# A change to a kernel

A Trainium2 kernel in raw Bass. Each change is traced through the code before it is run; then its result is given, and at the end why.

## The inputs

The reference program's inputs, by name, type and shape:

~~~text
x: float32 [50000, 96]
src: int32 [25000]
dst: int32 [25000]
edge_attr_4: float32 [25000, 4]
L0_gnn_W: float32 [2, 96, 384]
L0_gnn_att_src: float32 [2, 4, 96]
L0_gnn_att_dst: float32 [2, 4, 96]
L0_gnn_bias: float32 [2, 96]
L0_gnn_gamma: float32 [2, 96]
L0_gnn_beta: float32 [2, 96]
L1_gnn_W: float32 [96, 96]
L1_gnn_att_src: float32 [4, 24]
L1_gnn_att_dst: float32 [4, 24]
L1_gnn_bias: float32 [96]
L1_gnn_gamma: float32 [96]
L1_gnn_beta: float32 [96]
L2_gnn_W1: float32 [96, 96]
L2_gnn_b1: float32 [96]
L2_gnn_W2: float32 [96, 96]
L2_gnn_b2: float32 [96]
L3_gnn_W_node: float32 [96, 96]
L3_gnn_b_node: float32 [96]
L3_gnn_g_node: float32 [96]
L3_gnn_beta_node: float32 [96]
L3_gnn_W_edge: float32 [4, 96]
L3_gnn_b_edge: float32 [96]
L3_gnn_g_edge: float32 [96]
L3_gnn_beta_edge: float32 [96]
L3_gnn_W_msg: float32 [288, 96]
L3_gnn_b_msg: float32 [96]
L3_gnn_g_msg: float32 [96]
L3_gnn_beta_msg: float32 [96]
~~~

## The kernel

This version passes the check below. Parts that the changes do not touch are left out, as marked.

~~~python
from contextlib import ExitStack
from dataclasses import dataclass
import concourse.bass as bass
from concourse import mybir
F32 = mybir.dt.float32
I32 = mybir.dt.int32
ALU = mybir.AluOpType
ACT = mybir.ActivationFunctionType
AX = mybir.AxisListType
N = 50000
E = 25000
D = 96
H = 4
DH = D // H
P = 125
NT = N // P
ET = E // P
K = 8
HALF = K // 2
NSTEP = NT // K
ESTEP = ET // K
ROW = D + 2 * H
# ... lines 23 to 29 stand in the diff
WIDE = ROW + 2 * D
NOWHERE = 1 << 20
BIG = 1.0e30
EPS = 1e-5
SLOPE = 0.2
def build(nc, A, out):
# ... lines 36 to 41 left out
        def at(self, count):
            return self.base + count
    def signal(name):
        if name not in signals:
            signals[name] = Signal(name)
        return signals[name]
    class Chain:
        def __init__(self, eng, sig, per, step=0):
            self.eng, self.sig, self.per, self.step, self.k = eng, sig, per, step, 0
        def link(self, ins):
            self.k += 1
            ins.then_inc(self.sig.sem, 1)
            self.eng.wait_ge(self.sig.sem, self.sig.at(self.per * self.step + self.k))
# ... lines 55 to 63 left out
    class Step:
# ... lines 65 to 72 left out
        def turn(self, R):
            return self.c // R if self.i is None else (self.U // R) * self.i + self.c // R
        def after(self, n):
            return self.c >= n
    def pipeline(eng, n, stages, U=2, woven=()):
# ... lines 78 to 101 left out
            beside(c, None, c)
    def dram(name, shape):
        return nc.dram_tensor(name, shape, F32, kind="Internal").ap()
    t_h0 = dram("t_h0", [N, ROW])
# ... lines 106 to 112 stand in the diff
    t_c2 = dram("t_c2", [N + ER, D])
    t_v = dram("t_v", [N + ER, D])
    e_h3 = dram("e_h3", [ER, D])
    e_q = dram("e_q", [E, D])
    d_nf = dram("d_nf", [N, AGG])
    e_rx = dram("e_rx", [ER, 2 * D])
# ... lines 119 to 125 stand in the diff
    def edge_rows(table, step, w=None, tiles=K):
        part = table if table.shape[0] == ER else table[N:N + ER, :]
        v = part.rearrange("(p t) d -> p t d", t=EP)[:, bass.ds(step * K, tiles), :]
        return v if w is None else v[:, :, 0:w] if isinstance(w, int) else v[:, :, w[0]:w[1]]
    def in_two(eng, out, in_, sig):
        for part in (slice(0, WHOLE), slice(WHOLE, P)):
            eng.dma_start(out[part], in_[part]).then_inc(sig.sem, 16)
    def row1(v):
        return v.rearrange("(a d) -> a d", a=1)
    def sbw(name, shape, dt=F32):
        return whole.enter_context(nc.sbuf_tensor(name, shape, dt))
# ... lines 137 to 140 left out
    out_idx = sbw("out_idx", [P, ET], I32)
    fix_idx = sbw("fix_idx", [P, 1], I32)
# ... lines 143 to 149 left out
    keep = sbw("keep", [P, EP])
    count = sbw("count", [P, EP])
    dinv = sbw("dinv", [P, EP])
    place = sbw("place", [P, ET])
# ... lines 154 to 159 left out
    GATHER = bass.IndirectOffsetOnAxis
    def prepare(last_f):
        with ExitStack() as ctx:
            def sb(name, shape, dt=F32):
                return ctx.enter_context(nc.sbuf_tensor(name, shape, dt))
# ... lines 165 to 175 left out
            turned = ctx.enter_context(nc.psum_tensor("turned", [P, 2, P], F32))
            s_ld, s_pool, s_nx = signal("load_a"), signal("pool_chain"), signal("load_b")
            s_dve, s_pe = signal("dve_chain"), signal("pe_done")
            block = ctx.enter_context(nc.Block())
            @block.sync
            def _(sp):
                sp.dma_start(src_idx[:, :], A["src"].rearrange("(p t) -> p t", t=ET)).then_inc(s_ld.sem, 16)
                sp.dma_start(dst_idx[:, :], A["dst"].rearrange("(p t) -> p t", t=ET)).then_inc(s_ld.sem, 16)
                sp.wait_ge(s_pool.sem, s_pool.at(1))
                sp.dma_start(next_i[0:P - 1, :],
                             A["dst"].rearrange("(p t) -> p t", t=ET)[1:P, 0:1],
                             allow_slow_non_contiguous=True).then_inc(s_nx.sem, 16)
# ... lines 188 to 203 left out
            def _(dve):
# ... lines 205 to 227 left out
                dve.wait_ge(s_pe.sem, s_pe.at(1))
# ... lines 229 to 236 left out
            def _(pe):
                pe.wait_ge(s_dve.sem, s_dve.at(14))
                pe.wait_ge(s_pool.sem, s_pool.at(3))
                pe.transpose(turned[:, 0, :], rep[:, 0, :], ident[0:P, 0:P])
                pe.transpose(turned[:, 1, :], rep[:, 1, :], ident[0:P, 0:P]).then_inc(s_pe.sem, 1)
# ... lines 242 to 245 left out
        s_pe.base += 1
    def places(last_f):
        with ExitStack() as ctx:
            def sb(name, shape, dt=F32):
                return ctx.enter_context(nc.sbuf_tensor(name, shape, dt))
            dst_f, one, own = sb("pl_dst", [P, ET]), sb("pl_one", [P, ET]), sb("pl_own", [P, ET])
# ... lines 252 to 258 stand in the diff
                                               signal("dev_ready"), signal("pos_cleared"))
            block = ctx.enter_context(nc.Block())
            @block.gpsimd
            def _(pool):
                pool.iota(own_i[:, :], pattern=[[1, ET]], base=N, channel_multiplier=EP).then_inc(s_pool.sem, 1)
# ... lines 264 to 271 stand in the diff
                c.link(dve.memset(zero[:, :], 0.0))
                dve.memset(keep[:, :], 0.0)
                dve.memset(count[:, :], 0.0)
# ... lines 275 to 282 left out
                c.link(dve.tensor_tensor(keep[:, 0:ET], last_f[:, :], ends_first[:, :], ALU.subtract))
                c.link(dve.tensor_reduce(keep[:, ET:ET + 1], ends_first[:, :], AX.X, ALU.add))
# ... lines 285 to 295 left out
                dve.wait_ge(s_pe.sem, s_pe.at(1))
# ... lines 297 to 301 left out
                dve.tensor_scalar(slot[:, 2:3], own[:, 0:1], float(ET - N), None, ALU.add)
                c.link(dve.tensor_scalar(slot[:, 1:2], slot[:, 0:1], -float(ET + 1), None, ALU.add))
                c.link(dve.tensor_tensor(slot[:, 3:4], slot[:, 1:2], keep[:, ET:ET + 1], ALU.mult))
# ... lines 305 to 307 left out
            def _(pe):
                pe.wait_ge(s_dve.sem, s_dve.at(5))
                pe.matmul(before[:, :], mask_f[:, :], count[:, ET - 1:ET], start=True, stop=True).then_inc(s_pe.sem, 1)
            @block.scalar
            def _(act):
                act.wait_ge(s_dve.sem, s_dve.at(16))
                nc.scalar.activation(dinv[:, :], dinv[:, :], ACT.Sqrt).then_inc(s_dev.sem, 1)
        s_dve.base += 21
# ... lines 316 to 322 stand in the diff
                                    in_offset=GATHER(ap=src_idx[:, t:t + 1], axis=0))\
                .then_inc(sig.sem, 16)
        pool.wait_ge(sig.sem, sig.at(16 * (hi - lo)))
    def indices():
        with ExitStack() as ctx:
            src_f = ctx.enter_context(nc.sbuf_tensor("in_src", [P, ET], F32))
            has = ctx.enter_context(nc.sbuf_tensor("in_has", [P, ET], F32))
            pos = ctx.enter_context(nc.sbuf_tensor("in_pos", [P, NT], F32))
            s_ld, s_dve = signal("load_a"), signal("dve_chain")
            block = ctx.enter_context(nc.Block())
            @block.sync
            def _(sp):
                sp.dma_start(pos[:, :], t_pos[0:N, :].rearrange("(p t) a -> p (t a)", t=NT)).then_inc(s_ld.sem, 16)
            @block.vector
            def _(dve):
                c = Chain(dve, s_dve, 4)
                c.link(dve.tensor_copy(src_f[:, :], src_idx[:, :]))
                dve.tensor_scalar(has[:, :], place[:, :], 0.0, None, ALU.is_gt)
                c.link(dve.tensor_tensor(place[:, :], place[:, :], src_f[:, :], ALU.subtract))
                c.link(dve.tensor_tensor(place[:, :], place[:, :], has[:, :], ALU.mult))
                c.link(dve.tensor_tensor(now_idx[:, :], place[:, :], src_f[:, :], ALU.add))
                c.done()
                dve.wait_ge(s_ld.sem, s_ld.at(16))
                dve.tensor_scalar(alone[:, :], pos[:, :], 0.0, None, ALU.is_equal)
# ... lines 347 to 361 left out
    def bn_coefficients(name, gram, n, gamma, beta, scale, shift, bias=None):
        with ExitStack() as ctx:
# ... lines 364 to 368 left out
            s_var, s_dev, s_pe = signal("var_ready"), signal("dev_ready"), signal("pe_done")
# ... lines 370 to 372 left out
            def _(sp):
                for k, v in [(0, gamma), (1, beta)] + ([(10, bias)] if bias is not None else []):
                    sp.dma_start(col[:, k:k + 1], v.rearrange("(d a) -> d a", a=1),
                                 allow_slow_non_contiguous=True).then_inc(s_ld.sem, 16)
            @block.vector
            def _(dve):
# ... lines 379 to 396 left out
                dve.wait_ge(s_pe.sem, s_pe.at(1))
# ... lines 398 to 401 left out
            def _(act):
                act.wait_ge(s_var.sem, s_var.at(1))
                nc.scalar.activation(col[:, 5:6], col[:, 5:6], ACT.Sqrt, bias=eps_col[0:D, :]).then_inc(s_dev.sem, 1)
            @block.tensor
            def _(pe):
                pe.wait_ge(s_dve.sem, s_dve.at(n_link - 2))
                pe.transpose(wide[:, 0, :], rep[:, 0, :], ident[0:D, 0:D])
                pe.transpose(wide[:, 1, :], rep[:, 1, :], ident[0:D, 0:D]).then_inc(s_pe.sem, 1)
# ... lines 410 to 424 left out
            def _(sp):
                sp.dma_start(w[:, :, :], W.rearrange("c (h d) -> c h d", h=heads)).then_inc(s_ld.sem, 16)
                sp.dma_start(a[:, 0, :, :], a_src.partition_broadcast(D)).then_inc(s_ld.sem, 16)
                sp.dma_start(a[:, 1, :, :], a_dst.partition_broadcast(D)).then_inc(s_ld.sem, 16)
# ... lines 429 to 452 left out
    def node_phase(name, kind, loads, stores, width, weights, gat=None, held=None, bias=None, gamma=None,
# ... lines 454 to 464 left out
        U = 8 if kind in ("first", "layer") or lone else 4
# ... lines 466 to 471 left out
        with ExitStack() as ctx:
            def sb(nm, shape, dt=F32):
                return ctx.enter_context(nc.sbuf_tensor(f"{name}_{nm}", shape, dt))
# ... lines 475 to 489 left out
            R_tmp = 8 if kind == "first" or kind == "layer" and edge else 4
# ... lines 491 to 497 left out
            if kind in ("layer", "gcn", "last"):
                R_mid = 8 if kind == "layer" and edge else 4
                mid = sb("mid", [P, R_mid, K, D])
# ... lines 501 to 508 stand in the diff
            s_in = [[signal(f"load_{c}{r}") for r in range(deeps[j])] for j, c in enumerate("abc"[:len(loads)])]
            s_out = [[signal(f"store_{c}{r}") for r in range(rings[j])] for j, c in enumerate("abcd"[:len(stores)])]
            s_w, s_set, s_front, s_pool = signal("weights"), signal("setup"), signal("front"), signal("pool_ready")
            s_var, s_dev, s_scale = signal("var_ready"), signal("dev_ready"), signal("scale_ready")
            s_var0, s_dev0, s_scale0 = signal("var0_ready"), signal("dev0_ready"), signal("scale0_ready")
            s_norm, s_h, s_tr, s_hT = signal("normed"), signal("h_ready"), signal("turned"), signal("hT_ready")
            s_mm, s_ev, s_ev2 = signal("product_ready"), signal("product_used"), signal("product_used2")
            s_dve, s_dve0, s_pc = signal("dve_chain"), signal("dve_chain0"), signal("pool_chain")
            s_hb, s_gram, s_affine = signal("h_bias"), signal("summed"), signal("affine_ready")
            s_dves, s_dves0 = signal("scale_chain"), signal("scale_chain0")
            used = {"first": s_h, "gat": s_h, "join": s_front, "layer": s_front, "gcn": s_front if lone else s_pool,
# ... lines 520 to 523 left out
            with nc.Block() as setup:
# ... lines 525 to 538 left out
                        sp.wait_ge(s_w.sem, s_w.at(16 * n_w))
                @setup.vector
                def _(dve):
                    dve.memset(hT[:, :, :, :], 1.0)
# ... lines 543 to 550 stand in the diff
            if gat is not None:
                gat_weights(name, wide, *gat)
            x_in = [t[:, :, :, 0:D] for t in ins]
            block = ctx.enter_context(nc.Block())
            def over(v):
                return v[:, :].unsqueeze(1).broadcast_to(W3)
            def dinv_of(t):
                return dinv[:, bass.ds(t.s * K, K)].unsqueeze(2).broadcast_to(W3)
            def aggr_of(t):
                return aggr[:, bass.ds(t.s * K, K), :]
# ... lines 561 to 566 left out
            def arrived(eng, t, which):
                for j in which:
                    sg = s_in[j][t.c % deeps[j]]
                    eng.wait_ge(sg.sem, sg.at(32 * (t.turn(deeps[j]) + 1)))
            def stored(eng, t, j):
                R = rings[j]
                if t.after(R):
                    eng.wait_ge(s_out[j][t.c % R].sem, s_out[j][t.c % R].at(32 * t.turn(R)))
            @block.sync
            def _(sp):
                def load(t, which, used):
                    R = deeps[which[0]]
# ... lines 579 to 581 left out
                    for j in which:
                        table, w = loads[j]
# ... lines 584 to 594 left out
                def store_h(t):
                    if kind == "last" and edge:
                        sp.wait_ge(s_h.sem, s_h.at(t.s + 1))
# ... lines 598 to 611 left out
                for sg in s_out:
                    for r, x in enumerate(sg):
                        sp.wait_ge(x.sem, x.at(32 * len(range(r, NS, len(sg)))))
                woven.sp_end(sp)
            @block.vector
            def _(dve):
                def stream_free(t):
                    stored(dve, t, 0)
                    if t.after(rings[0]):
                        dve.wait_ge(s_h.sem, s_h.at(t.s - rings[0] + 1))
                def front(t):
# ... lines 623 to 625 left out
                    if kind == "gat":
# ... lines 627 to 629 left out
                        dve.scalar_tensor_tensor(buf_h(t)[:, :, 0:D], held[:, bass.ds(t.s * K, K), :], 0.0,
                                                 buf_in(0, t), ALU.max, ALU.add).then_inc(s_h.sem, 1)
# ... lines 632 to 733 left out
            def _(act):
# ... lines 735 to 761 left out
                def relu(t):
                    act.wait_ge(s_front.sem, s_front.at(t.s + 1))
                    nc.scalar.activation(buf_h(t), buf_h(t), ACT.Relu).then_inc(s_h.sem, 1)
                def evacuate(t):
# ... lines 766 to 768 left out
                    nc.scalar.copy(hT[0:D, t.c % R_hT, :, :], pT[:, t.c % R_pT, :, 0:HALF * P]).then_inc(s_hT.sem, 1)
                def back(t):
# ... lines 771 to 778 left out
                    nc.scalar.copy(buf_out(1, t)[:, :, 0:ROW], pO[:, t.b, :, 0:ROW]).then_inc(s_ev2.sem, 1)
# ... lines 780 to 790 left out
            def _(pe):
                def turn(t):
                    pe.wait_ge(s_h.sem, s_h.at(t.s + 1))
                    if t.after(R_pT):
                        pe.wait_ge(s_hT.sem, s_hT.at(t.s + 1 - R_pT))
                    for k in range(K):
                        last = pe.transpose(pT[:, t.c % R_pT, k // HALF, (k % HALF) * P:(k % HALF + 1) * P],
                                            buf_h(t)[:, k, 0:D], ident[0:P, 0:P])
                    last.then_inc(s_tr.sem, 1)
# ... lines 800 to 822 left out
                if kind == "last" and lone:
                    gram_edge(pe, gram, zeros, True)
                both = [(N1, turn), (N1 + to_product, product)]
                pipeline(pe, NS, (both[::-1] if product_first else both)
                         + ([(B + 1, sums_of)] if kind == "last" else []), U)
                if kind == "last" and edge:
                    gram_edge(pe, gram, zeros, False)
# ... lines 830 to 847 stand in the diff
                @block.gpsimd
                def _(pool):
                    woven.pool(pool)
            else:
                @block.gpsimd
                def _(pool):
                    def batch_norm(t):
                        c = Chain(pool, s_pc, 1, t.s)
                        o = held[:, bass.ds(t.s * K, K), :]
                        c.link(pool.tensor_tensor(o, o, over(bn_s), ALU.mult))
                        pool.nop(nofuse=True)
                        pool.tensor_tensor(o, o, over(bn_t), ALU.add).then_inc(s_pool.sem, 1)
                    def add_bias(t):
                        pool.wait_ge(s_h.sem, s_h.at(t.s + 1))
# ... lines 862 to 886 left out
        for sg in s_in + s_out:
# ... lines 888 to 890 left out
        if normed:
            once += [s_var, s_dev, s_scale, s_dves]
            s_dve.base += {"first": 3, "join": 4, "layer": 3, "last": 4}[kind] * NS
# ... lines 894 to 899 left out
        if kind not in ("first", "gat"):
            once += [s_front]
        if kind != "first" and not lone:
            once += [s_pool]
        if kind in ("gat", "join", "layer") or edge:
            once += [s_pc]
        if kind == "last":
            once += [s_gram]
        if kind == "layer":
# ... lines 909 to 915 stand in the diff
            x.base += NS
        woven.count_up()
    def gram_step(pe, gram, x):
        for k in range(K):
            last = pe.matmul(gram, x[:, k, 0:D], x[:, k, 0:AGG], start=False, stop=False)
        return last
    def gram_edge(pe, gram, zeros, start):
        pe.matmul(gram, zeros[:, 0:D], zeros[:, :], start=start, stop=not start)
    def aggregate_phase(name, held, gram, lo, hi):
        with ExitStack() as ctx:
# ... lines 926 to 965 stand in the diff
                gram_edge(pe, gram, zeros, True)
                def add_up(t):
                    pe.wait_ge(s_h.sem, s_h.at(t.s + 1))
# ... lines 969 to 979 stand in the diff
        for idx, table, ring, w, sig in parts:
            for k in range(K):
                pool.indirect_dma_start(out=ring[:, k, 0:w], out_offset=None, in_=table,
                                        in_offset=GATHER(ap=idx[:, s * K + k:s * K + k + 1], axis=0))\
# ... lines 984 to 991 stand in the diff
            ins = dve.scalar_tensor_tensor(sums[:, b, k, :], prev, same[:, b, k:k + 1], msg[:, k, :],
                                           ALU.mult, ALU.add)
            if k < K - 1:
                chain.link(ins)
            else:
                ins.then_inc(s_m.sem, 1)
# ... lines 998 to 1007 stand in the diff
                pe.matmul(pc[:, :], mask_f[:, :], tail, start=True, stop=True).then_inc(s_pe.sem, 1)
            @block.vector
# ... lines 1010 to 1030 stand in the diff
            def sb(nm, shape):
                return ctx.enter_context(nc.sbuf_tensor(f"{name}_{nm}", shape, F32))
            fw, bw, den = sb("fw", [P, H, ET]), sb("bw", [P, H, ET]), sb("den", [P, H, ET])
            rep, cand = sb("rep", [P, 2, H, P]), sb("cand", [P, 2, H, P])
            ends, carry = sb("ends", [P, 2, H]), sb("carry", [P, 2, H])
            pen_f, pen_b = sb("pen_f", [P, ET]), sb("pen_b", [P, ET])
            turned = ctx.enter_context(nc.psum_tensor(f"{name}_turned", [P, 2, 512], F32))
            summed = ctx.enter_context(nc.psum_tensor(f"{name}_summed", [P, 2, H], F32))
            s_dve, s_pe, s_exp = signal("dve_chain"), signal("pe_done"), signal("act_done")
# ... lines 1040 to 1042 left out
            def _(dve):
# ... lines 1044 to 1059 left out
                dve.wait_ge(s_pe.sem, s_pe.at(1))
# ... lines 1061 to 1074 left out
                dve.wait_ge(s_pe.sem, s_pe.at(2))
# ... lines 1076 to 1084 left out
            def _(act):
                act.wait_ge(s_dve.sem, s_dve.at(9))
                nc.scalar.activation(e, e, ACT.Exp)
                nc.scalar.activation(e_self, e_self, ACT.Exp).then_inc(s_exp.sem, 1)
            @block.tensor
            def _(pe):
                pe.wait_ge(s_dve.sem, s_dve.at(3))
                for j in range(2):
                    for h in range(H):
                        last = pe.transpose(turned[:, j, h * P:(h + 1) * P], rep[:, j, h, :], ident[0:P, 0:P])
                last.then_inc(s_pe.sem, 1)
                pe.wait_ge(s_dve.sem, s_dve.at(11))
                pe.matmul(summed[:, 0, :], mask_f[:, :], ends[:, 0, :], start=True, stop=True)
                pe.matmul(summed[:, 1, :], mask_b[:, :], ends[:, 1, :], start=True, stop=True).then_inc(s_pe.sem, 1)
# ... lines 1099 to 1101 left out
    def gat_edges(name, table, W, with_mlp=False, with_term=False):
        with ExitStack() as outer:
            def sbo(nm, shape, dt=F32):
                return outer.enter_context(nc.sbuf_tensor(f"{name}_{nm}", shape, dt))
            zT = sbo("zT", [D, 2 * ESTEP, HALF * P])
            e, e_self, alpha = sbo("e", [P, H, ET]), sbo("es", [P, H, ET]), sbo("alpha", [P, H, ET])
            with ExitStack() as ctx:
                xs = ctx.enter_context(nc.sbuf_tensor(f"{name}_xs", [P, 2, K, ROW], F32))
                xd = ctx.enter_context(nc.sbuf_tensor(f"{name}_xd", [P, 2, K, ROW], F32))
                s_g = [[signal(f"gather_{c}{b}") for b in range(2)] for c in "ab"]
# ... lines 1112 to 1119 left out
                def _(pool):
                    for s in range(ESTEP):
                        b = s % 2
                        if s >= 2:
                            pool.wait_ge(s_used.sem, s_used.at(s - 1))
                        gather_step(pool, s, [(src_idx, table, xs[:, b], ROW, s_g[0][b]),
                                              (dst_idx, table, xd[:, b], ROW, s_g[1][b])])
                if mlp is not None:
                    @block.sync
                    def _(sp):
                        mlp.load(sp)
                if term is not None:
                    @block.sync
                    def _(sp):
                        term.load(sp)
                        pipeline(sp, ESTEP, [(1, term.store)])
                        term.stored(sp)
                @block.vector
                def _(dve):
# ... lines 1139 to 1142 left out
                    def body(s, b, q, first):
                        for sg in s_g:
                            dve.wait_ge(sg[b].sem, sg[b].at(16 * K * (q + 1)))
# ... lines 1146 to 1159 left out
                def _(pe):
                    def turn(t):
                        pe.wait_ge(s_used.sem, s_used.at(t.s + 1))
                        if t.after(2):
                            pe.wait_ge(s_hT.sem, s_hT.at(t.s - 1))
                        for k in range(K):
                            last = pe.transpose(pT[:, t.b, k // HALF, (k % HALF) * P:(k % HALF + 1) * P],
                                                zr[:, t.b, k, :], ident[0:P, 0:P])
                        last.then_inc(s_tr.sem, 1)
# ... lines 1169 to 1177 left out
                def _(act):
                    def keep(t):
                        act.wait_ge(s_tr.sem, s_tr.at(t.s + 1))
                        nc.scalar.copy(zT[:, bass.ds(2 * t.s, 2), :],
                                       pT[:, t.b, :, 0:HALF * P]).then_inc(s_hT.sem, 1)
# ... lines 1183 to 1186 left out
                    pipeline(act, ESTEP, [(0, keep)] + ([(0, mlp.features)] if mlp is not None else [])
# ... lines 1188 to 1195 left out
                term.count_up()
            for sg in s_g:
                sg[0].base += 16 * K * ((ESTEP + 1) // 2)
# ... lines 1199 to 1210 stand in the diff
                s_zc, s_tr, s_hT, s_mm = signal("h_ready"), signal("turned"), signal("hT_ready"), signal("product_ready")
                s_ev, s_w, s_al, s_part = signal("product_used"), signal("weights"), signal("front"), signal("normed")
                zc = sb("zc", [D, 2, 2, HALF * P])
                w = sb("w", [D, H * D])
                pY = ctx.enter_context(nc.psum_tensor(f"{name}_pY", [P, K, 512], F32))
# ... lines 1216 to 1218 left out
                def _(pool):
                    for s in range(ESTEP):
                        pool.wait_ge(s_m.sem, s_m.at(s + 1))
                        scatter_step(pool, sums[:, s % 2], s_sc[s % 2], s)
                    pool.wait_ge(s_sc[0].sem, s_sc[0].at(16 * K * ((ESTEP + 1) // 2)))
# ... lines 1224 to 1230 stand in the diff
                        at = bass.ds(t.s * K, K)
                        dve.tensor_copy(al[:, t.b, :, :], alpha[:, :, at].rearrange("p h k -> p k h"))
                        dve.tensor_copy(same[:, t.c % 4, :], same_f[:, at]).then_inc(s_al.sem, 1)
                    def one_sum(c, t, k):
                        if k == 0:
                            if t.after(1):
                                dve.wait_ge(s_m.sem, s_m.at(t.s))
                            if t.after(2):
# ... lines 1239 to 1241 left out
                        prev = sums[:, t.b, k - 1, :] if k else sums[:, 1 - t.b, K - 1, :]
                        ins = dve.scalar_tensor_tensor(sums[:, t.b, k, :], prev, same[:, t.c % 4, k:k + 1],
                                                       msg[:, t.b, k, :], ALU.mult, ALU.add)
# ... lines 1245 to 1284 left out
                def _(sp):
                    sp.dma_start(w[:, :], W).then_inc(s_w.sem, 16)
                @block.scalar
                def _(act):
                    act.wait_ge(s_set.sem, s_set.at(1))
                    def fetch(t):
                        if t.after(2):
                            act.wait_ge(s_mm.sem, s_mm.at(2 * (t.s - 1)))
                        nc.scalar.copy(zc[:, t.b], zT[:, bass.ds(2 * t.s, 2), :]).then_inc(s_zc.sem, 1)
# ... lines 1294 to 1345 left out
    def close_first(name, rows_, heads):
        with ExitStack() as ctx:
            pc = ctx.enter_context(nc.psum_tensor(f"{name}_pc", [P, D], F32))
            s_pe, s_dve = signal("pe_done"), signal("dve_chain")
            block = ctx.enter_context(nc.Block())
            @block.tensor
            def _(pe):
                pe.matmul(pc[:, :], mask_f[:, :], rows_[:, ET - 1, :], start=True, stop=True).then_inc(s_pe.sem, 1)
            @block.vector
            def _(dve):
                dve.tensor_reduce(rows_[:, ET, :], heads[:, :, :].rearrange("p k d -> p d k"), AX.X, ALU.add)\
                    .then_inc(s_dve.sem, 1)
                dve.wait_ge(s_dve.sem, s_dve.at(1))
                dve.wait_ge(s_pe.sem, s_pe.at(1))
                dve.tensor_tensor(rows_[:, ET, :], rows_[:, ET, :], pc[:, :], ALU.add)
        s_pe.base += 1
        s_dve.base += 1
    def gather_beside(ctx, name, table, rows_, heads):
        gate = ctx.enter_context(nc.sbuf_tensor(f"{name}_gate", [P, 2, K], F32))
        part = ctx.enter_context(nc.sbuf_tensor(f"{name}_part", [P, K, D], F32))
        s_g, s_run = [signal(f"gather_{c}{b}") for c in "ab" for b in range(2)], signal("run_chain")
        links = 1 + K + 2
        def pool_(pool):
            for t in range(ET):
                r = t // K % 4
                if t % K == 0 and t >= 4 * K:
                    pool.wait_ge(s_g[r].sem, s_g[r].at(16 * K * (t // K // 4)))
                pool.indirect_dma_start(out=rows_[:, t, :], out_offset=None, in_=table,
                                        in_offset=GATHER(ap=now_idx[:, t:t + 1], axis=0)).then_inc(s_g[r].sem, 16)
        def dve_(dve):
            def sums(t):
                c = Chain(dve, s_run, links, t.s)
                dve.wait_ge(s_g[t.c % 4].sem, s_g[t.c % 4].at(16 * K * (t.turn(4) + 1)))
# ... lines 1379 to 1387 left out
    def rows_beside(ctx, name, rows_, e, e_self):
        xs = ctx.enter_context(nc.sbuf_tensor(f"{name}_xs", [P, 2, K, WIDE], F32))
        xd = ctx.enter_context(nc.sbuf_tensor(f"{name}_xd", [P, 2, K, WIDE], F32))
        s_g = [[signal(f"gather_{c}{b}") for b in range(2)] for c in "ab"]
        s_used, s_pad = signal("inputs_used"), signal("pad_stored")
        s_own = [signal(f"own_store_{b}") for b in range(2)]
        def pool_(pool):
            for s in range(ESTEP):
# ... lines 1396 to 1401 left out
                for idx, ring, sig in ((src_idx, xs, s_g[0][b]), (dst_idx, xd, s_g[1][b])):
                    for k in range(K):
                        pool.indirect_dma_start(out=ring[:, b, k, :], out_offset=None, in_=t_g,
                                                in_offset=GATHER(ap=idx[:, s * K + k:s * K + k + 1], axis=0))\
                            .then_inc(sig.sem, 16)
        def dve_(dve):
            def take(t):
                for sg in s_g:
                    dve.wait_ge(sg[t.b].sem, sg[t.b].at(16 * K * (t.q + 1)))
                at = bass.ds(t.s * K, K)
                own, other = xd[:, t.b], xs[:, t.b]
                dve.tensor_tensor(rows_[:, at, :], other[:, :, 0:D], own[:, :, 0:D], ALU.subtract)
                dve.tensor_tensor(e[:, :, at], other[:, :, D:D + H].rearrange("p k h -> p h k"),
                                  own[:, :, D + H:ROW].rearrange("p k h -> p h k"), ALU.add)
                dve.tensor_tensor(e_self[:, :, at], own[:, :, D:D + H].rearrange("p k h -> p h k"),
                                  own[:, :, D + H:ROW].rearrange("p k h -> p h k"), ALU.add).then_inc(s_used.sem, 1)
            return [(0, ESTEP, take)]
        def sp_(sp):
            def store(t):
                sp.wait_ge(s_g[1][t.b].sem, s_g[1][t.b].at(16 * K * (t.q + 1)))
# ... lines 1422 to 1438 left out
    def weighted_sums(name, rows_, alpha, heads):
        CH = 5
# ... lines 1441 to 1468 left out
            def _(pool):
                for h in range(H):
                    pool.wait_ge(s_sum.sem, s_sum.at(h + 1))
                    if h >= 2:
                        pool.wait_ge(s_got.sem, s_got.at(h - 1))
                    pool.tensor_tensor(ended[:, h % 2], rows_[:, 0:ET, h * DH:(h + 1) * DH],
                                       tail_first[:, :].unsqueeze(2).broadcast_to([P, ET, DH]), ALU.mult)\
                        .then_inc(s_end.sem, 1)
# ... lines 1477 to 1480 left out
    class EdgeMlp:
        def __init__(self, ctx, name, wmsg):
            def sb(nm, shape, dt=F32):
                return ctx.enter_context(nc.sbuf_tensor(f"{name}_{nm}", shape, dt))
# ... lines 1485 to 1500 left out
            s_pe, s_set, s_acc = signal("mlp_done"), signal("mlp_setup"), signal("squared")
            def load(sp):
# ... lines 1503 to 1509 left out
                sp.dma_start(bm[D:AGG, :], row1(A["L3_gnn_b_msg"])).then_inc(s_ld.sem, 16)
            def prepare_shift(dve):
                dve.memset(shift[:, :], 0.0).then_inc(s_set.sem, 1)
            def coefficients(dve):
# ... lines 1514 to 1527 left out
                dve.wait_ge(s_pe.sem, s_pe.at(1))
# ... lines 1529 to 1532 left out
            def features(t):
                act = nc.scalar
                act.copy(now[:, t.b], attr[:, bass.ds(t.s * K, K), :]).then_inc(s_now.sem, 1)
                for h in range(2):
# ... lines 1537 to 1539 left out
                    act.copy(aT[:, h, :], pT[:, 0:HALF * P]).then_inc(s_hT.sem, 1)
                for h in range(2):
# ... lines 1542 to 1544 left out
                    act.activation(r[:, h, :], pY[0:D, h, 0:HALF * P], ACT.Relu, bias=cols[:, 0:1],
                                   accum_out=acc[:, 0, bass.ds(2 * t.s + h, 1)]).then_inc(s_ev.sem, 1)
                    act.wait_ge(s_ev.sem, s_ev.at(2 * t.s + h + 1))
                    act.activation(r2[:, :], r[:, h, :], ACT.Square,
                                   accum_out=acc[:, 1, bass.ds(2 * t.s + h, 1)]).then_inc(s_acc.sem, 1)
# ... lines 1550 to 1568 left out
            def shift_product(pe):
                pe.wait_ge(s_dve.sem, s_dve.at(8))
                pe.matmul(pC, shift[:, :], wraw[:, :], start=True, stop=True).then_inc(s_pe.sem, 1)
# ... lines 1572 to 1583 left out
    class EdgeTerm:
        def __init__(self, ctx, name, wmsg):
            def sb(nm, shape, dt=F32):
                return ctx.enter_context(nc.sbuf_tensor(f"{name}_{nm}", shape, dt))
# ... lines 1588 to 1591 left out
            be = sb("be", [D, 1])
# ... lines 1593 to 1599 left out
            def load(sp):
# ... lines 1601 to 1617 left out
            def features(t):
                act = nc.scalar
                act.copy(now[:, t.b], attr[:, bass.ds(t.s * K, K), :]).then_inc(s_now.sem, 1)
                for j in range(2):
                    act.wait_ge(s_ta.sem, s_ta.at(2 * t.s + j + 1))
                    act.copy(aT[:, j, :], pA[0:4, 0:HALF * P]).then_inc(s_aT.sem, 1)
# ... lines 1624 to 1634 left out
            def turn(t):
# ... lines 1636 to 1664 left out
            self.load, self.store, self.stored, self.prepare, self.wait_loads = load, store, stored, prepare, wait_loads
# ... lines 1666 to 1671 left out
    def message_edges(name, gram, rows_, heads):
        CH = 5
        CW = ET // CH
        R = 8
        with ExitStack() as ctx:
            def sb(nm, shape, dt=F32):
                return ctx.enter_context(nc.sbuf_tensor(f"{name}_{nm}", shape, dt))
# ... lines 1679 to 1681 left out
            msg = sb("msg", [P, 2, K, AGG])
            zeros = sb("zeros", [P, AGG])
# ... lines 1684 to 1686 left out
            first, after = sb("first", [P, D]), sb("after", [P, D])
# ... lines 1688 to 1694 left out
            s_g = [signal(f"gather_{c}{b}") for c in "ab" for b in range(2)]
            s_q, s_h = [signal(f"load_c{r}") for r in range(4)], [signal(f"own_load_{j}") for j in range(CH)]
# ... lines 1697 to 1701 left out
            s_relu, s_st = signal("normed"), signal("summed")
            links = 1 + K + 2
            with nc.Block() as block:
                @block.sync
                def _(sp):
# ... lines 1707 to 1719 left out
                    def load(t):
# ... lines 1721 to 1733 left out
                def _(pool):
                    pool.wait_ge(s_first.sem, s_first.at(32))
                    pool.nop(nofuse=True)
                    pool.indirect_dma_start(out=e_h3, out_offset=GATHER(ap=end_idx[:, :], axis=0), in_=first[:, :],
                                            in_offset=None).then_inc(s_end.sem, 16)
                    def gather(t):
                        if t.after(R):
                            pool.wait_ge(s_pre.sem, s_pre.at(t.s - R + 1))
                        for k in range(K):
                            at = t.s * K + k
                            pool.indirect_dma_start(out=x[:, t.s % R, k, :], out_offset=None, in_=t_v,
                                                    in_offset=GATHER(ap=now_idx[:, at:at + 1], axis=0))\
                                .then_inc(s_g[t.s % 4].sem, 16)
                    def add(t):
                        r = t.s % 4
                        pool.wait_ge(s_g[r].sem, s_g[r].at(16 * K * (t.s // 4 + 1)))
                        pool.wait_ge(s_q[r].sem, s_q[r].at(32 * (t.s // 4 + 1)))
                        pool.tensor_tensor(x[:, t.s % R], x[:, t.s % R], q[:, r], ALU.add).then_inc(s_x.sem, 1)
                    written_out(ESTEP, [(0, gather), (1, add)])
                @block.vector
                def _(dve):
# ... lines 1755 to 1768 left out
                    for j in range(CH):
                        at = slice(j * CW, (j + 1) * CW)
                        dve.wait_ge(s_h[j].sem, s_h[j].at(32))
# ... lines 1772 to 1775 left out
                    dve.tensor_copy(after[:, :], pN[:, :]).then_inc(s_mask.sem, 1)
# ... lines 1777 to 1781 left out
                    def sum_up(t):
                        dve.wait_ge(s_mm.sem, s_mm.at(t.s + 1))
                        dve.wait_ge(s_x.sem, s_x.at(t.s + 1))
                        if t.after(2):
                            dve.wait_ge(s_st.sem, s_st.at(t.s - 1))
# ... lines 1787 to 1800 left out
                def _(act):
                    act.wait_ge(s_set.sem, s_set.at(1))
                    def rows_back(t):
# ... lines 1804 to 1806 left out
                        nc.scalar.copy(xT[:, t.b], pX[:, t.b, :, 0:HALF * P]).then_inc(s_xT.sem, 1)
                    def relu(t):
                        act.wait_ge(s_pre.sem, s_pre.at(t.s + 1))
                        nc.scalar.activation(msg[:, t.b, :, 0:D], msg[:, t.b, :, 0:D], ACT.Relu).then_inc(s_relu.sem, 1)
                    written_out(ESTEP, [(0, rows_back), (1, relu)])
                @block.tensor
                def _(pe):
# ... lines 1814 to 1816 left out
                    pe.matmul(pN[:, :], pick[:, :], first[:, :], start=True, stop=True).then_inc(s_next.sem, 1)
                    pe.wait_ge(s_w.sem, s_w.at(16))
                    pe.wait_ge(s_spread.sem, s_spread.at(1))
                    def turn(t):
                        if t.after(2):
                            pe.wait_ge(s_xT.sem, s_xT.at(t.s - 1))
                        for k in range(K):
                            last = pe.transpose(pX[:, t.b, k // HALF, (k % HALF) * P:(k % HALF + 1) * P],
                                                rows_[:, t.s * K + k, :], ident[0:P, 0:P])
                        last.then_inc(s_tx.sem, 1)
# ... lines 1827 to 1835 left out
                    def total(t):
                        pe.wait_ge(s_relu.sem, s_relu.at(t.s + 1))
                        gram_step(pe, gram, msg[:, t.b]).then_inc(s_st.sem, 1)
# ... lines 1839 to 1857 left out
    def final_rows(name, rows_):
        with ExitStack() as ctx:
            def sb(nm, shape, dt=F32):
                return ctx.enter_context(nc.sbuf_tensor(f"{name}_{nm}", shape, dt))
# ... lines 1862 to 1865 left out
            with nc.Block() as block:
                @block.sync
                def _(sp):
                    for s in range(ES):
                        r = s % 4
                        if s >= 4:
                            sp.wait_ge(s_out[r].sem, s_out[r].at(16 * K * (s // 4)))
                            sp.nop(nofuse=True)
                        in_two(sp, x[:, r], edge_rows(e_xc, s), s_in[0][r])
                        in_two(sp, c[:, r], edge_rows(e_nf, s), s_in[1][r])
                @block.vector
                def _(dve):
                    for s in range(ES):
                        r = s % 4
                        chain = Chain(dve, s_dve, 3, s)
                        for sg in s_in:
                            dve.wait_ge(sg[r].sem, sg[r].at(32 * (s // 4 + 1)))
# ... lines 1883 to 1917 left out
    for layer in range(2):
        with ExitStack() as ctx:
            held = in_sbuf(ctx, f"held{layer}", [P, NT, D])
# ... lines 1921 to 2001 left out
~~~

## The check

Each version is built for the chip and then run in the instruction-level simulator with its race detector on. The run must end, and the outputs must be finite and agree with the reference within bounds. A version can fail by a data race, a semaphore race, a deadlock, NaN or inf, wrong values, a read of memory that it has not written, or a refusal by the build. The simulator fills memory that was never written with NaN and refuses most reads of bytes that still belong to an earlier tile.

## Change 1, to the kernel above

~~~diff
--- before.py
+++ after.py
@@ -23,7 +23,6 @@
 AGG = D + 1
 SPARE = 2 * K * P
 WHOLE = P // 16 * 16
-CLEAR = (N + SPARE) // P // 16
 EP = ET + K
 ES = EP // K
 ER = P * EP
@@ -106,7 +105,7 @@
     t_x1 = dram("t_x1", [N, ROW])
     t_g = dram("t_g", [N, WIDE])
     t_pos = dram("t_pos", [N + SPARE, 1])
-    d_y = dram("d_y", [N, D])
+    d_y = dram("d_y", [N + SPARE, D])
     d_xb = dram("d_xb", [N, D])
     d_xc = dram("d_xc", [N, D])
     t_c1 = dram("t_c1", [N + ER, D])
@@ -119,7 +118,6 @@
     e_xb = dram("e_xb", [ER, D])
     e_xc = dram("e_xc", [ER, D])
     e_nf = dram("e_nf", [ER, AGG])
-    t_agg = dram("t_agg", [N + SPARE, AGG])
     def rows(table, step, w=None, tiles=K):
         v = table[0:N, :].rearrange("(p t) d -> p t d", t=NT)[:, bass.ds(step * tiles, tiles), :]
         return v if w is None else v[:, :, 0:w] if isinstance(w, int) else v[:, :, w[0]:w[1]]
@@ -252,7 +250,7 @@
             own_i, off = sb("pl_own_i", [P, ET], I32), sb("pl_off", [P, ET])
             first_seg, ends_first = sb("pl_first", [P, ET]), sb("pl_ends", [P, ET])
             away, fin = sb("pl_away", [P, ET + 1]), sb("pl_fin", [P, ET + 1])
-            zero = sb("pl_zero", [P, (N + SPARE) // P])
+            zero = sb("pl_zero", [P, max((N + SPARE) // P, SPARE // P * D)])
             slot = sb("pl_slot", [P, 4])
             before = ctx.enter_context(nc.psum_tensor("pl_before", [P, 1], F32))
             s_dve, s_pool, s_pe, s_dev, s_z = (signal("dve_chain"), signal("pool_chain"), signal("pe_done"),
@@ -264,8 +262,10 @@
             @block.sync
             def _(sp):
                 sp.wait_ge(s_dve.sem, s_dve.at(1))
-                sp.dma_start(t_pos.rearrange("(p t) a -> p (t a)", p=P), zero[:, :]).then_inc(s_z.sem, 16)
-                sp.wait_ge(s_z.sem, s_z.at(16))
+                sp.dma_start(t_pos.rearrange("(p t) a -> p (t a)", p=P), zero[:, 0:(N + SPARE) // P]).then_inc(s_z.sem, 16)
+                sp.dma_start(d_y[N:N + SPARE, :].rearrange("(p t) d -> p (t d)", p=P), zero[:, 0:SPARE // P * D])\
+                    .then_inc(s_z.sem, 16)
+                sp.wait_ge(s_z.sem, s_z.at(32))
             @block.vector
             def _(dve):
                 c = Chain(dve, s_dve, 21)
@@ -316,7 +316,7 @@
         s_pool.base += 1
         s_pe.base += 1
         s_dev.base += 1
-        s_z.base += 16
+        s_z.base += 32
     def gather_places(pool, sig, lo, hi):
         for t in range(lo, hi):
             pool.indirect_dma_start(out=place[:, t:t + 1], out_offset=None, in_=t_pos,
@@ -501,8 +501,7 @@
             if kind == "last":
                 zeros = sb("zeros", [P, AGG])
             if kind == "first":
-                blank = sb("blank", [P, 2, CLEAR * AGG])
-                s_clear, s_placed = signal("cleared"), [signal(f"scatter_{b}") for b in range(2)]
+                s_placed = [signal(f"scatter_{b}") for b in range(2)]
             pT = ctx.enter_context(nc.psum_tensor(f"{name}_pT", [D, R_pT, 2, 512], F32))
             pO = ctx.enter_context(nc.psum_tensor(f"{name}_pO", [P, 2, HALF, 256] if kind == "last" else [P, 2, K, 128],
                                                   F32))
@@ -543,8 +542,6 @@
                     if kind == "last":
                         dve.memset(outs[2][:, :, :, :], 1.0)
                         dve.memset(zeros[:, :], 0.0)
-                    if kind == "first":
-                        dve.memset(blank[:, :, :], 0.0)
                     dve.memset(wide[:, :], 0.0).then_inc(s_set.sem, 1)
             s_set.base += 1
             s_w.base += 16 * n_w
@@ -830,18 +827,12 @@
             if kind == "first":
                 @block.gpsimd
                 def _(pool):
-                    table = t_agg.rearrange("(p t) d -> p (t d)", t=(N + SPARE) // P)
-                    w = 2 * CLEAR * AGG
-                    for c in range(8):
-                        pool.dma_start(table[:, c * w:(c + 1) * w].rearrange("p (a w) -> p a w", a=2),
-                                       blank[:, :, :]).then_inc(s_clear.sem, 16)
-                        for t in range(c * ET // 8, (c + 1) * ET // 8):
-                            sg = s_placed[t // K % 2]
-                            if t % K == 0 and t >= 2 * K:
-                                pool.wait_ge(sg.sem, sg.at(16 * K * (t // K // 2)))
-                            pool.indirect_dma_start(out=t_pos, out_offset=GATHER(ap=out_idx[:, t:t + 1], axis=0),
-                                                    in_=place[:, t:t + 1], in_offset=None).then_inc(sg.sem, 16)
-                    pool.wait_ge(s_clear.sem, s_clear.at(16 * 8))
+                    for t in range(ET):
+                        sg = s_placed[t // K % 2]
+                        if t % K == 0 and t >= 2 * K:
+                            pool.wait_ge(sg.sem, sg.at(16 * K * (t // K // 2)))
+                        pool.indirect_dma_start(out=t_pos, out_offset=GATHER(ap=out_idx[:, t:t + 1], axis=0),
+                                                in_=place[:, t:t + 1], in_offset=None).then_inc(sg.sem, 16)
                     for b in range(2):
                         pool.wait_ge(s_placed[b].sem, s_placed[b].at(16 * K * len(range(b, ESTEP, 2))))
             elif lone:
@@ -909,7 +900,6 @@
             once += [s_var0, s_dev0, s_scale0, s_norm, s_dves0, s_affine]
             s_dve0.base += 3 * NS
         if kind == "first":
-            s_clear.base += 16 * 8
             for b in range(2):
                 s_placed[b].base += 16 * K * len(range(b, ESTEP, 2))
         for x in once:
@@ -926,40 +916,28 @@
             c = ctx.enter_context(nc.sbuf_tensor(f"{name}_c", [P, 4, K, AGG], F32))
             zeros = ctx.enter_context(nc.sbuf_tensor(f"{name}_zeros", [P, AGG], F32))
             s_y = [signal(f"store_a{b}") for b in range(4)]
-            s_c = [signal(f"store_b{b}") for b in range(4)]
-            s_h, s_st, s_z, s_cp = signal("h_ready"), signal("summed"), signal("setup"), signal("pool_ready")
+            s_h, s_st, s_z = signal("h_ready"), signal("summed"), signal("setup")
             s_pos = signal("placed")
             block = ctx.enter_context(nc.Block())
             @block.sync
             def _(sp):
                 def load(t):
-                    if t.after(4):
-                        sp.wait_ge(s_cp.sem, s_cp.at(t.s - 3))
-                        sp.nop(nofuse=True)
-                        sp.wait_ge(s_st.sem, s_st.at(t.s - 3))
-                        sp.nop(nofuse=True)
                     in_two(sp, held[:, bass.ds(t.s * K, K), :], rows(d_y, t.s), s_y[t.c % 4])
-                    in_two(sp, c[:, t.c % 4], rows(t_agg, t.s), s_c[t.c % 4])
                 pipeline(sp, NSTEP, [(0, load)], 4)
             @block.vector
             def _(dve):
-                dve.memset(zeros[:, :], 0.0).then_inc(s_z.sem, 1)
-                def add(t):
+                dve.memset(zeros[:, :], 0.0)
+                dve.memset(c[:, :, :, :], 1.0).then_inc(s_z.sem, 1)
+                dve.wait_ge(s_z.sem, s_z.at(1))
+                def take(t):
                     dve.wait_ge(s_y[t.c % 4].sem, s_y[t.c % 4].at(32 * (t.turn(4) + 1)))
-                    dve.wait_ge(s_c[t.c % 4].sem, s_c[t.c % 4].at(32 * (t.turn(4) + 1)))
-                    dve.memset(c[:, t.c % 4, :, D], 1.0)
-                    dve.tensor_tensor(c[:, t.c % 4, :, 0:D], c[:, t.c % 4, :, 0:D], held[:, bass.ds(t.s * K, K), :],
-                                      ALU.add).then_inc(s_h.sem, 1)
-                pipeline(dve, NSTEP, [(0, add)], 4)
+                    if t.after(4):
+                        dve.wait_ge(s_st.sem, s_st.at(t.s - 3))
+                    dve.tensor_copy(c[:, t.c % 4, :, 0:D], held[:, bass.ds(t.s * K, K), :]).then_inc(s_h.sem, 1)
+                pipeline(dve, NSTEP, [(0, take)], 4)
             @block.gpsimd
             def _(pool):
                 gather_places(pool, s_pos, lo, hi)
-            @block.scalar
-            def _(act):
-                def keep(t):
-                    act.wait_ge(s_h.sem, s_h.at(t.s + 1))
-                    nc.scalar.copy(held[:, bass.ds(t.s * K, K), :], c[:, t.c % 4, :, 0:D]).then_inc(s_cp.sem, 1)
-                pipeline(act, NSTEP, [(0, keep)], 4)
             @block.tensor
             def _(pe):
                 pe.wait_ge(s_z.sem, s_z.at(1))
@@ -969,11 +947,10 @@
                     gram_step(pe, gram, c[:, t.c % 4]).then_inc(s_st.sem, 1)
                 pipeline(pe, NSTEP, [(0, add_up)], 4)
                 gram_edge(pe, gram, zeros, False)
-        for sg in s_y, s_c:
-            for r, x in enumerate(sg):
-                x.base += 32 * len(range(r, NSTEP, 4))
+        for r, x in enumerate(s_y):
+            x.base += 32 * len(range(r, NSTEP, 4))
         s_z.base += 1
-        for x in (s_h, s_st, s_cp):
+        for x in (s_h, s_st):
             x.base += NSTEP
         s_pos.base += 16 * (hi - lo)
     def gather_step(pool, s, parts):
@@ -984,8 +961,8 @@
                     .then_inc(sig.sem, 16)
     def scatter_step(pool, sums, sig, s):
         for k in range(K):
-            pool.indirect_dma_start(out=t_agg, out_offset=GATHER(ap=out_idx[:, s * K + k:s * K + k + 1], axis=0),
-                                    in_=sums[:, k, :], in_offset=None).then_inc(sig.sem, 16)
+            pool.indirect_dma_start(out=d_y, out_offset=GATHER(ap=out_idx[:, s * K + k:s * K + k + 1], axis=0),
+                                    in_=sums[:, k, :], in_offset=None, compute_op=ALU.add).then_inc(sig.sem, 16)
     def run_sums(dve, chain, s, b, ks, sums, same, msg, s_m):
         for k in ks:
             prev = sums[:, b, k - 1, :] if k else sums[:, 1 - b, K - 1, :]
@@ -998,10 +975,9 @@
                 dve.wait_ge(s_m.sem, s_m.at(s + 1))
     def close_segments(name, tail):
         with ExitStack() as ctx:
-            carry = ctx.enter_context(nc.sbuf_tensor(f"{name}_before", [P, AGG], F32))
-            row = ctx.enter_context(nc.sbuf_tensor(f"{name}_row", [P, 2, AGG], F32))
-            pc = ctx.enter_context(nc.psum_tensor(f"{name}_pc", [P, AGG], F32))
-            s_pe, s_dve, s_g, s_s = signal("pe_done"), signal("dve_chain"), signal("gather_a0"), signal("scatter_0")
+            carry = ctx.enter_context(nc.sbuf_tensor(f"{name}_before", [P, D], F32))
+            pc = ctx.enter_context(nc.psum_tensor(f"{name}_pc", [P, D], F32))
+            s_pe, s_dve, s_s = signal("pe_done"), signal("dve_chain"), signal("scatter_0")
             block = ctx.enter_context(nc.Block())
             @block.tensor
             def _(pe):
@@ -1010,21 +986,15 @@
             def _(dve):
                 dve.wait_ge(s_pe.sem, s_pe.at(1))
                 dve.tensor_copy(carry[:, :], pc[:, :]).then_inc(s_dve.sem, 1)
-                dve.wait_ge(s_g.sem, s_g.at(16))
-                dve.wait_ge(s_dve.sem, s_dve.at(1))
-                dve.tensor_tensor(row[:, 1, :], row[:, 0, :], carry[:, :], ALU.add).then_inc(s_dve.sem, 1)
             @block.gpsimd
             def _(pool):
-                pool.indirect_dma_start(out=row[:, 0, :], out_offset=None, in_=t_agg,
-                                        in_offset=GATHER(ap=fix_idx[:, :], axis=0)).then_inc(s_g.sem, 16)
-                pool.wait_ge(s_dve.sem, s_dve.at(2))
+                pool.wait_ge(s_dve.sem, s_dve.at(1))
                 pool.nop(nofuse=True)
-                pool.indirect_dma_start(out=t_agg, out_offset=GATHER(ap=fix_idx[:, :], axis=0), in_=row[:, 1, :],
-                                        in_offset=None).then_inc(s_s.sem, 16)
+                pool.indirect_dma_start(out=d_y, out_offset=GATHER(ap=fix_idx[:, :], axis=0), in_=carry[:, :],
+                                        in_offset=None, compute_op=ALU.add).then_inc(s_s.sem, 16)
                 pool.wait_ge(s_s.sem, s_s.at(16))
         s_pe.base += 1
-        s_dve.base += 2
-        s_g.base += 16
+        s_dve.base += 1
         s_s.base += 16
     def softmax(name, e, e_self, alpha, factor):
         with ExitStack() as ctx:
@@ -1199,12 +1169,12 @@
                 sg[1].base += 16 * K * (ESTEP // 2)
             s_used.base += ESTEP
             softmax(name, e[:, :, :], e_self[:, :, :], alpha[:, :, :], 1.0 / H)
-            sums = sbo("sums", [P, 2, K, AGG])
+            sums = sbo("sums", [P, 2, K, D])
             with ExitStack() as ctx:
                 def sb(nm, shape, dt=F32):
                     return ctx.enter_context(nc.sbuf_tensor(f"{name}_{nm}", shape, dt))
                 al = sb("al", [P, 2, K, H])
-                msg = sb("msg", [P, 2, K, AGG])
+                msg = sb("msg", [P, 2, K, D])
                 same = sb("same", [P, 4, K])
                 s_sc = [signal(f"scatter_{b}") for b in range(2)]
                 s_dve, s_m, s_set = signal("dve_chain"), signal("sums_ready"), signal("setup")
@@ -1224,7 +1194,6 @@
                     pool.wait_ge(s_sc[1].sem, s_sc[1].at(16 * K * (ESTEP // 2)))
                 @block.vector
                 def _(dve):
-                    dve.memset(msg[:, :, :, :], 1.0)
                     dve.memset(sums[:, :, :, :], 0.0).then_inc(s_set.sem, 1)
                     dve.wait_ge(s_set.sem, s_set.at(1))
                     def gates(t):
~~~

### Trace

1. The hunks, in order.
- `CLEAR` goes.
- `d_y` grows from [50000, 96] to [52000, 96].
- `t_agg` goes.
- `places`: `zero` becomes [125, max(416, 1536)]. A second DMA zeroes the spare rows of `d_y`. `s_z` is waited at 32 and its base steps by 32.
- `node_phase("first")`: `blank`, its memset, `s_clear` and the eight clearing DMAs go. The scatter into `t_pos` becomes one flat loop.
- `aggregate_phase`: `s_c`, `s_cp`, the ACT `keep` and the waits inside `load` go. DVE now copies `held` into `c`.
- `scatter_step` and `close_segments`: both accumulate into `d_y`. `row` and the gather go, and `s_dve.base` steps by 1.
- `gat_edges`: `sums` and `msg` narrow from 97 to 96 columns, and the memset of `msg` goes.

2. Shapes in `places`. (N + SPARE) // P = 52000 // 125 = 416, and `zero[:, 0:416]` matches `t_pos` viewed as [125, 416]. The spare part of `d_y` is 2000 rows, which is [125, 16 * 96] = [125, 1536], and `zero[:, 0:1536]` matches. Both DMAs follow `sp.wait_ge(s_dve.sem, s_dve.at(1))`, the link of the memset over all of `zero`. The only printed wait on `s_z` is for 32, the full count of two DMAs, so neither can stand in for the other. The base of 32 agrees.

3. Are the spare rows of `d_y` written before an accumulate reads them? The zeroing in `places` covers rows 50000 to 51999. Ordinary rows need a node phase to store `d_y` before the scatters. The call order is in left-out lines. The printed end of a node phase waits for every store of `s_out`, so a phase that stores `d_y` leaves it landed.

4. The `first` scatter. Previously c ran 0..7 with 25 values of t each, 200 in all; now `range(ET)` is the same 200. At t = 16, slot 0 waits for 16*8*1 = 128; at t = 192 (step 24, slot 0) it waits for 16*8*12. The final waits are 13 and 12 steps' worth. Nothing printed still reads `blank` or `s_clear`.

5. `scatter_step`. `sums[:, k, :]` is [125, 96], matching a row of `d_y`. Accumulation is issued from gpsimd, where the Trainium skill's DMA page places it. Can two accumulates hit one row at once? A step's spare slots come from `out_idx`, computed in left-out lines; SPARE is 2*K*P, two steps' worth. Pool issues step s after `s_m.at(s + 1)`, and `sums[:, s % 2]` is reused every second step. The wait after `if t.after(2):` in `one_sum` is left out, so the order of steps s and s + 2 on spare rows rests on an unseen line. A real node row is meant for one run end per partition, with `fix_idx` handling the crossing later.

6. `close_segments`. DVE copies `pc` to `carry` and increments once; pool waits for `s_dve.at(1)` and accumulates. The old gather and its wait leave together, and `s_dve.base += 1` equals the single increment. The preceding scatters are all waited for by pool: 16*8*13 in slot 0 and 16*8*12 in slot 1. That order closes on the lines `pool.wait_ge(s_sc[0].sem, ...)` and `pool.wait_ge(s_sc[1].sem, ...)`.

7. Narrower `msg`. Column 96 of the old tile held the 1.0 and no longer exists. Sums use `sums[:, t.b, k, :]` and `msg[:, t.b, k, :]`, both 96 wide. The fill of `msg[..., 0:D]` is in left-out lines. The caller passing `tail` to `close_segments` is also unseen; a slice of 96 columns would fit `pc`.

8. `aggregate_phase`, ring `c`. `take(t)` for t >= 4 waits for `s_st.at(t.s - 3)`: t = 4 needs 1 (step 0 summed), t = 25 needs 22 (steps 0 to 21), t = 49 needs 46 (steps 0 to 45). Slot t % 4 was last read by step t - 4, so the reuse is covered. Column 96 holds 1.0 from the memset, and DVE waits on `s_z.at(1)` before its first copy. `zeros` is memset earlier on the same strict-FIFO DVE queue. Nothing else writes column D.

9. `aggregate_phase`, the loads. The old `load` held step t until `s_cp.at(t.s - 3)` and `s_st.at(t.s - 3)`, so the DVE wait on step t - 4's loads had been passed. Both waits are gone and nothing replaces them. `held` has its own columns per step, so destination bytes do not need them. Do the semaphores? `in_two(...)` adds 16 twice to `s_y[t.c % 4]`, and there are four signals for 50 steps.
- Step 0 raises `s_y[0]` by 32, and `take(0)` waits for base + 32.
- Step 4 issues at once, raising `s_y[0]` by another 32; steps 8, 12 and on follow with no wait.
- DVE's wait for 32 can therefore be met by, say, 27 from step 0 and 5 from step 4.
- Mid-run, step 24 waits for 32*7 = 224 on `s_y[0]` while steps 28 and 32 may already add to it.
- At the end, step 45 waits for 32*12 = 384 on `s_y[1]`, and step 49 can supply part of it.

10. Could queue order save this? All loads are issued from SP. The Trainium skill's page on DMA bandwidth and descriptors says completion is not FIFO per issuing engine. It also says two DMAs in flight on one semaphore let a wait pass before the earlier has landed. With 125 partitions the DMAs split into 112 and 13. On HWDGE those give k = 16 and k = 13, with the sequencer writing the remaining 3 at once for the 13-partition part. Step 4's early increments thus need no data at all. No printed line on SP waits for `s_h`, `s_st` or `s_y` before the next use.

11. Consequence. The wait in `take` is met by different increments, and `tensor_copy` can read `held` columns still being written. Elsewhere `gather_beside` waits on `s_g[r]` before refilling its count even though `rows_` is not a ring, which is the guard missing here.

12. Weighing. Spare-row accumulation rests on an unseen wait and is only possible. The unguarded reuse of `s_y` is present in program order from step 4 on, whenever `aggregate_phase` runs. The forecast is a semaphore race on the `store_a` signals; the data race on `held` is its consequence.

Verdict before the run: it fails with a semaphore race (chance of passing: 12 in 100).

### Result

The version failed with a semaphore race.

~~~text
SemaphoreRace: DVE (I-6258) waits for semaphore $113 store_a0 >= 256, which can be met by SP (I-6159) (incremented it to 240), SP (I-6160) (incremented it to 256) and also by SP (I-6167) (incremented it to 272), SP (I-6168) (incremented it to 288): on hardware the wait may pass after either.
~~~

## Trying a fix

Steps 9 to 11 found this: `store_a0` is `s_y[0]`, DVE's 256 is met by SP's 240 and 256, and SP's next pair, 272 and 288, is not held back. `load` needs SP to wait for `s_h` from `take` of step t - 4, which follows that wait.

~~~diff
--- before.py
+++ after.py
@@ -923,4 +923,7 @@
             def _(sp):
                 def load(t):
+                    if t.after(4):
+                        sp.wait_ge(s_h.sem, s_h.at(t.s - 3))
+                        sp.nop(nofuse=True)
                     in_two(sp, held[:, bass.ds(t.s * K, K), :], rows(d_y, t.s), s_y[t.c % 4])
                 pipeline(sp, NSTEP, [(0, load)], 4)
~~~

Step 4 waits for one `s_h` increment, step 49 for 46, so each refill of a signal follows DVE's wait on its previous use. No cycle arises: `take` of step t - 4 needs only its own loads and the sum of step t - 8. The printed bases already fit. The remaining risk is a fault that this message hid, in the accumulation into `d_y` or in left-out lines that still assume 97 columns; it is the smaller weight. Chance of passing: 85 in 100.

The patched version passed the check.

The pass confirms that the missing order on the four `s_y` signals was the fault, and that nothing behind it fails the check. The patched version was not run on a chip. The patch cures: `s_h.at(t.s - 3)` proves that `take` of step t - 4 has passed its wait. It gives up SP's loads running freely ahead; at most four steps are outstanding. An SP wait on `s_y[t.c % 4]` itself, at `32 * t.turn(4)`, would also order the refill.

## Why change 1 failed

The rule is the check's: a DMA's increment that a wait does not count, but that could help to meet it, has to be ordered after that wait, or after the increments that it does count. The Trainium skill's DMA page gives the ground: DMAs complete out of order, and two in flight on one semaphore can fill each other's count. Before the change, `sp.wait_ge(s_cp.sem, s_cp.at(t.s - 3))` and the `s_st` wait supplied this, since both follow `add` of step t - 4.

A chip can be harmed: the same page reports stale partitions on trn2 from two in-flight DMAs that share a semaphore, so `tensor_copy` could read `held` before it lands. This kernel was not run on a chip.

The trace in hindsight. The forecast was right. Step 9 decided it, and step 10 closed the escape through queue order; both hold.

Steps 3, 5 and 7 leaned on left-out lines: the call order, the wait after `if t.after(2):` in `one_sum`, and the fill of `msg`. The patched version keeps the accumulating scatters unchanged, so they cause no failure in the simulator; on a chip they were not run. The early copy of `held` is a consequence of the same fault, and the new wait removes it.

To carry over. When a change removes buffer-reuse waits because the destination is no longer a ring, check whether those waits also kept a rotating DMA semaphore to one outstanding use. Even when the bytes need no order, the signal's next increments must be ordered after the wait that does not count them, or after the increments which that wait counts.
